# A change to a kernel

A Trainium2 kernel in raw Bass. Each change is traced through the code before it is run; then its result is given, and at the end why.

## The inputs

From the reference program:

~~~python
kernel_name = 'mk_macaron_d2_jaxref_r8_ec32c8'
~~~

The reference program's inputs, by name, type and shape:

~~~text
L0_attn_x: float32 [16, 256, 128]
L0_attn_Wq: float32 [128, 128]
L0_attn_Wk: float32 [128, 128]
L0_attn_Wv: float32 [128, 128]
L0_attn_Wbeta: float32 [16, 128]
L0_attn_bbeta: float32 [16]
L0_attn_Wmix: float32 [16, 128]
L0_attn_bmix: float32 [16]
L0_attn_Wgate: float32 [8, 128]
L0_attn_bgate: float32 [8]
L0_attn_Wout: float32 [128, 128]
L0_attn_bout: float32 [128]
L0_attn_ln_g: float32 [128]
L0_attn_ln_b: float32 [128]
L0_ffn_CB: float32 [128, 128]
L0_ffn_SCB: float32 [128]
L0_ffn_bias: float32 [128]
L1_attn_Wk: float32 [128, 128]
L1_attn_bk: float32 [128]
L1_attn_gk: float32 [128]
L1_attn_betak: float32 [128]
L1_attn_Wq: float32 [128, 128]
L1_attn_bq: float32 [128]
L1_attn_gq: float32 [128]
L1_attn_betaq: float32 [128]
L1_attn_Wv: float32 [128, 128]
L1_attn_bv: float32 [128]
L1_attn_gv: float32 [128]
L1_attn_betav: float32 [128]
L1_ffn_Wq: float32 [128, 128]
L1_ffn_bq: float32 [128]
L1_ffn_Wk: float32 [128, 128]
L1_ffn_bk: float32 [128]
L1_ffn_Wv: float32 [128, 128]
L1_ffn_bv: float32 [128]
L1_ffn_Wo: float32 [128, 128]
L1_ffn_bo: float32 [128]
L1_ffn_router_w: float32 [128, 1]
L1_ffn_router_b: float32 [1]
L1_ffn_W1: float32 [4, 128, 512]
L1_ffn_b1: float32 [4, 512]
L1_ffn_W2: float32 [4, 512, 128]
L1_ffn_b2: float32 [4, 128]
L1_ffn_ln1_g: float32 [128]
L1_ffn_ln1_b: float32 [128]
L1_ffn_ln2_g: float32 [128]
L1_ffn_ln2_b: float32 [128]
~~~

## The kernel

This version passes the check below. Parts that the changes do not touch are left out, as marked.

~~~python
from contextlib import ExitStack
import numpy as np
import concourse.bass as bass
from concourse import mybir
ALU = mybir.AluOpType
ACT = mybir.ActivationFunctionType
AX_X = mybir.AxisListType.X
F32 = mybir.dt.float32
BF16 = mybir.dt.bfloat16
I32 = mybir.dt.int32
P = 128
SEQS, T = 16, 256
TILES = SEQS * T // P
TP = 4
N = TP * P
PAIRS = TILES // TP
# ... lines 17 to 24 left out
PHASES = ("ffn", "linear", "ffn", "experts", "attn", "experts")
# ... lines 26 to 34 left out
PACK = {}
# ... lines 36 to 43 left out
def need(engine, sem, value):
    if not isinstance(value, int) or value > 0:
        engine.wait_ge(sem, value)
class Link:
    def __init__(self, engine, sem, index, per):
        self.engine, self.sem, self.start, self.per, self.k = engine, sem, index * per, per, 0
    def __call__(self, instruction):
        instruction.then_inc(self.sem, 1)
        self.k += 1
        need(self.engine, self.sem, self.start + self.k)
# ... lines 54 to 57 left out
def program(nc, x, pack, rows, w1, w2, out):
    with ExitStack() as ctx:
        def sb(name, shape, dt=F32, scope=ctx):
            return scope.enter_context(nc.sbuf_tensor(name, shape, dt))
        def sem(name):
            return ctx.enter_context(nc.semaphore(name))
# ... lines 64 to 66 left out
        X = sb("X", [P, TILES, P])
# ... lines 68 to 80 left out
        ve2 = sb("ve2", [P, TP])
        rs2 = sb("rs2", [P, TP])
# ... lines 83 to 97 left out
        with ExitStack() as early:
# ... lines 99 to 104 left out
            I1 = sb("I1", [P, 512], scope=early)
# ... lines 106 to 119 left out
            mx = sb("mx", [P, TP, H0], scope=early)
# ... lines 121 to 140 left out
            HG = sb("HG", [P, TP, P], scope=early)
# ... lines 142 to 174 left out
        EG = sb("EG", [P, TP, P])
# ... lines 176 to 186 left out
        setup_done = sem("setup_done")
# ... lines 188 to 194 stand in the diff
            rstd = sem("ffn_rstd")
# ... lines 196 to 244 left out
        class A:
# ... lines 246 to 279 left out
            mx = sem("heads_mx")
# ... lines 281 to 338 left out
        schedule, runs, xp = [], {}, 1
        for name in PHASES:
            schedule.append((name, runs.get(name, 0), xp))
            runs[name] = runs.get(name, 0) + 1
            xp += 1
        def token_stats(dve, src, st_, mv_, ve_, link, var_sem):
# ... lines 345 to 351 left out
            dve.tensor_scalar(ve_[:, :], mv_[:, :, 1], LN_EPS, None, ALU.add).then_inc(var_sem, 1)
        def token_norm(dve, src, dst, mv_, rs_):
# ... lines 354 to 368 stand in the diff
            for n in range(-1, first):
                step(n, n % 2, *stages(n))
# ... lines 371 to 389 stand in the diff
            sp.dma_start(W[:, :], pack).then_inc(w_loaded, 16)
            sp.dma_start(R[:, 0:2, :].rearrange("p r c -> p (r c)"),
                         rows[0:2 * P].partition_broadcast(P)).then_inc(w_loaded, 16)
            for n in range(PAIRS):
                sp.dma_start(X[:, TP * n:TP * n + TP, :],
                             x[N * n:N * n + N, :].rearrange("(t p) c -> p t c", p=P)).then_inc(x_loaded, 16)
            sp.dma_start(R[:, 2:, :].rearrange("p r c -> p (r c)"),
                         rows[2 * P:].partition_broadcast(P)).then_inc(rest_loaded, 16)
            for e in range(EXPERTS):
                sp.dma_start(W1[:, e, :], w1[e]).then_inc(rest_loaded, 16)
                sp.dma_start(W2[:, e, :, :], w2[e].rearrange("(k p) c -> p k c", p=P)).then_inc(rest_loaded, 16)
            def experts(run, xp):
                g8 = 8 * run
                def move_max(n, b, par):
                    written, loaded = (A.mwr0, A.mwr1)[b], (A.ml0, A.ml1)[b]
                    need(sp, (A.m0ev, A.m1ev)[b], n + (g8 + 1))
                    sp.dma_start(scr_m[b].rearrange("s h t -> h s t"), MH[b][:, :, :]).then_inc(written, 16)
                    need(sp, written, n * 16 + (16 * g8 + 16))
                    for a in range(2):
                        r = 64 * a + SLOTS * D1
                        sp.dma_start(QS[par][r:r + 2, b, :, :],
                                     scr_m[b].rearrange("s (g a) t -> a s g t", a=2)[a]).then_inc(loaded, 16)
                def load_parts(n, b, par):
                    for a in range(2):
                        for scr, dst in ((scr_q, QS), (scr_k, KS)):
# ... lines 415 to 421 stand in the diff
                    if pre:
                        need(sp, A.parts, n * 2 + (2 * g8 + 4))
                        need(sp, A.qkl0, n * 64 + 64 * (g8 + 1))
                        need(sp, A.qkl1, n * 64 + 64 * (g8 + 1))
                        for b in range(2):
                            h = slice(T * b, T * b + T)
                            for scr, pt, at, src in ((scr_q, PQ[0], 0, (0, 3)), (scr_q, PQ[0], 3, (0, 2)),
                                                     (scr_q, PQ[0], 5, (0, 1)), (scr_k, PQ[1], 0, (0, 0)),
                                                     (scr_k, PQ[1], 3, (1, 1)), (scr_k, PQ[1], 5, (2, 3))):
                                k = SLOTS - at if at == 5 else (3, 2)[at == 3]
                                if src[1] > src[0]:
                                    s = pt[:, src[0]:src[1], h]
                                else:
                                    s = over(pt[:, src[0]:src[0] + 1, h], [P, k, T])
                                sp.dma_start(scr[b, at:at + k].rearrange("s r t -> r s t"), s).then_inc(A.scr, 16)
                        need(sp, A.scr, n * 192 + 192 * (g8 + 2))
                        if att:
                            need(sp, A.s, n * 32 + (32 * g8 - 16))
                        load_parts(n + 1, 0, other)
                    if mx:
                        move_max(n, 0, par)
                    if pre:
                        if att:
                            need(sp, A.s, n * 32 + 32 * g8)
                        load_parts(n + 1, 1, other)
                if run == 0:
                    sp.wait_ge(A.ones, 1)
                    for b in range(2):
                        for a in range(2):
# ... lines 451 to 462 stand in the diff
        @block.gpsimd
        def _(pool):
# ... lines 465 to 467 left out
            def ffn(run, xp):
                def step(n, par, pre, mid, main):
# ... lines 470 to 482 stand in the diff
                        if post and i == 6:
                            power(L.var2, L.rstd2, n, ve2, rs2)
                        if post and i == 7:
                            need(pool, L.hn, n)
                            pool.tensor_tensor(HG[:, :, :], HN[:, :, :], row4("lng"), ALU.mult).then_inc(L.hg, 1)
                            need(pool, L.hg, n)
                            pool.tensor_tensor(HG[:, :, :], HG[:, :, :], row4("lnb"), ALU.add).then_inc(L.xd, 1)
                        if main:
                            j = n * 8 + i
                            need(pool, L.bcused, j * 3 + 2)
                            need(pool, L.scopied, j * 2 + 1)
                            need(pool, L.av, j - 1)
                            s = SS[i % 2][:, 256:512].rearrange("p (o t) -> p o t", o=1)
                            pool.tensor_tensor(A0[i % 2][:, 2:4, :],
                                               DD0[i % 2][:, 512:1024].rearrange("p (j t) -> p j t", j=2),
                                               over(s, [P, 2, T]), ALU.mult).then_inc(L.a1, 1)
                            need(pool, L.bcused, j * 3 + 3)
                            need(pool, L.scopied, j * 2 + 2)
                            s = SS[i % 2][:, 512:768].rearrange("p (h o t) -> p h o t", h=2, o=1)
# ... lines 502 to 516 stand in the diff
                    if mx:
                        need(pool, A.vev, c + 1)
                        need(pool, A.pv, c * 32 - 32)
                        bv = over(row("bv").rearrange("p (o h d) -> p o h d", o=1, h=H1), [P, TP, H1, D1])
                        pool.tensor_tensor(V1[par][:, :, :, 0:D1],
                                           VS[:, :, :].rearrange("p t (h d) -> p t h d", h=H1), bv,
                                           ALU.add).then_inc(A.vcopied, 1)
                    if pre:
                        for h in range(2):
                            need(pool, A.hi, c * 2 + (3 + h))
                            pool.tensor_tensor(qkr[h][:, :], qk32[h][:, :], PQ[h][:, 0, :],
                                               ALU.subtract).then_inc(A.r1, 1)
                    if fin:
                        power(E.var, E.rstd, c - 3, ve3, rs3)
                    if pre:
                        for h in range(2):
                            need(pool, A.mid, c * 2 + (3 + h))
                            pool.tensor_tensor(PQ[h][:, 2, :], qkr[h][:, :], PQ[h][:, 1, :],
# ... lines 535 to 545 stand in the diff
                        need(pool, A.zg, c - 1)
                        need(pool, E.acc, c * 4 - 15)
                        pool.tensor_tensor(XS[par][:, :, :], ZG[:, :, :], row4("ln1b"), ALU.add).then_inc(A.x1, 1)
                    if mx:
                        need(pool, A.norm, c + 1)
# ... lines 551 to 557 stand in the diff
                        pool.memset(V1[b][:, :, :, :], 0.0).then_inc(A.vzero, 1)
                    pool.wait_ge(A.vzero, 2)
# ... lines 560 to 566 stand in the diff
                    return over(R[:, k:k + 3, :].rearrange("p (o k) c -> p o (k c)", o=1), [P, TP, 3 * P])
                def step(n, par, pre, mid, main):
                    other = 1 - par
                    if pre:
                        power(V.var, V.rstd, n + 3, ve, rs)
                    if mid:
                        need(pool, V.norm12, n + 2)
                        w = KQV[other][:, :, :, :].rearrange("p t k c -> p t (k c)")
                        pool.tensor_tensor(w, w, rows3("agk"), ALU.mult).then_inc(V.g, 1)
# ... lines 576 to 588 stand in the diff
                pool.memset(VG[b][:, :, :, :], 0.0).then_inc(consts_done, 1)
# ... lines 590 to 594 left out
            run_phases(pool, {"ffn": ffn, "linear": linear, "experts": experts, "attn": attn})
        @block.scalar
        def _(act):
            def ffn(run, xp):
                def step(n, par, pre, mid, main):
# ... lines 600 to 609 stand in the diff
                            need(act, L.e0, n + 2)
                            act.activation(E1[:, :, :], E0[:, :, :], ACT.Exp).then_inc(L.e1, 1)
                        if (main, pre)[i == 7]:
# ... lines 613 to 619 left out
                        if (i == 0 and post) or (i == 4 and main):
# ... lines 621 to 646 left out
                        if pre and i == 6:
                            need(act, L.bT, n + 2)
                            bt = bank[7][:, :].rearrange("p (b t) -> p b t", b=2)
# ... lines 650 to 656 stand in the diff
# ... lines 657 to 659 left out
# ... lines 660 to 666 stand in the diff
# ... lines 667 to 672 left out
                    for i in range(SLOTS_H):
# ... lines 674 to 677 left out
                        if att:
# ... lines 679 to 696 left out
                        if kind == "W1" and (post, exp, fin)[lag - 2]:
                            relu(n - lag, e, k)
                        if (i == 1 and post) or (i in (9, 17, 25) and att):
                            copy_sums(i)
                        if pre and i == 16:
# ... lines 702 to 708 stand in the diff
                        need(act, V.turned, n + 3)
                        need(act, V.proj, n * 4 + 8)
                        act.activation(YVT[:, :], bank[0][:, :], ACT.Copy).then_inc(V.copied, 1)
                    if main:
                        for t in range(TP):
                            need(act, V.nmx, n * 2 + (1 + t // 2))
                            act.activation(PA[:, t, :], bank[5 + t // 2][:, (t % 2) * T:(t % 2) * T + T], ACT.Exp,
                                           bias=nmx[:, t:t + 1], accum_out=esum[:, t:t + 1]).then_inc(V.e, 1)
                        for u in range(2):
                            need(act, V.pT, n * 2 + (1 + u))
                            act.activation(PAT[u][:, :], bank[3 + u][:, :], ACT.Copy).then_inc(V.pc, 1)
                    if mid:
                        for h in range(2):
# ... lines 722 to 728 stand in the diff
        @block.tensor
        def _(pe):
            ident = wt("ident")
            def ffn(run, xp):
# ... lines 733 to 739 stand in the diff
                        last.then_inc(F.mm, 1)
                    if mid:
                        need(pe, F.norm, n + (8 * run + 2))
# ... lines 743 to 749 stand in the diff
# ... lines 750 to 779 left out
                def turn_sums(n, main, b):
                    for t in (2 * b, 2 * b + 1):
# ... lines 782 to 784 left out
                        elif main:
# ... lines 786 to 789 left out
                        for r in range(4):
# ... lines 791 to 797 stand in the diff
                        after = (n, i + 1, par) if i < 7 else (n + 1, 0, other)
                        after = after if (pre if i == 7 else main) else None
                        if post and i == 0:
                            turn_sums(n, main, 0)
                        if main:
                            decays(n, i, par, 2)
                        if after:
# ... lines 805 to 808 left out
                            scores(*after, 0)
                            decays(*after, 0)
# ... lines 811 to 851 left out
                        if pre and i == 6:
# ... lines 853 to 859 left out
                            for t in range(TP):
# ... lines 861 to 867 stand in the diff
# ... lines 868 to 902 left out
                def project(src, weight, done):
                    for t in range(TP):
# ... lines 905 to 911 stand in the diff
                        return n + (1 - lag + g8) if not isinstance(n, int) else min(max(n - lag + 1, 0), PAIRS) + g8
                    for i in range(SLOTS_H):
                        b, s = i // 16, i % 16
                        q = c * 32 + (i - 32)
                        if att:
# ... lines 917 to 926 left out
                        if mx:
# ... lines 928 to 936 left out
                            last.then_inc(A.mx, 1)
# ... lines 938 to 996 left out
                        if mx and i == 20:
# ... lines 998 to 1003 left out
                        if post and i == 26:
                            need(pe, A.m0ev, upto(0))
# ... lines 1006 to 1016 stand in the diff
                    if main:
                        need(pe, V.kqc, n * 2 + 2)
                        for t in range(TP):
                            last = pe.matmul(bank[5 + t // 2][:, (t % 2) * T:(t % 2) * T + T],
                                             kqT[0][:, t * P:(t + 1) * P],
                                             kqT[1][:, (t // 2) * T:(t // 2) * T + T], start=True, stop=True)
                            if t % 2:
                                last.then_inc(V.s, 1)
                    if pre:
                        need(pe, V.norm, n + 3)
                        for t in range(TP):
                            last = pe.transpose(bank[0][:, t * P:(t + 1) * P], YV[par][:, t, :], ident)
                        last.then_inc(V.turned, 1)
                        need(pe, V.copied, n + 3)
                        a0 = PACK["kqv"][0]
                        for t in range(TP):
                            need(pe, V.biased, n * 4 + (t + 7))
                            pe.matmul(bank[1 + t % 2][:, 0:3 * P], YVT[:, t * P:(t + 1) * P], W[:, a0:a0 + 3 * P],
                                      start=True, stop=True).then_inc(V.proj, 1)
                    if main:
                        need(pe, V.e, n * 4 + 4)
                        for u in range(2):
                            for t in range(TP):
                                last = pe.transpose(bank[3 + u][:, t * P:(t + 1) * P], PA[:, t, u * P:(u + 1) * P],
# ... lines 1041 to 1047 stand in the diff
                                                 KQV[par][:, 2 * (t // 2) + u, 2, :], start=(u == 0), stop=(u == 1))
                        last.then_inc(V.av, 1)
                    if mid:
                        need(pe, V.kqv, n + 2)
                        for h in range(2):
# ... lines 1053 to 1060 stand in the diff
        @block.vector
        def _(dve):
            def xs(n):
                return lambda t: X[:, bass.ds(n * TP + t, 1), :].rearrange("p o c -> p (o c)")
            def ffn(run, xp):
                def step(n, par, pre, mid, main):
                    if mid:
                        need(dve, F.rstd, n + (8 * run + 2))
# ... lines 1069 to 1075 stand in the diff
                    if main:
# ... lines 1077 to 1084 stand in the diff
                    for u in range(2):
                        need(dve, L.pt, n * 4 + (2 * b + u - 3))
                        last = dve.tensor_scalar(den[:, u, :], ps[u][:, :, D0], DEN_EPS, None, ALU.add)
# ... lines 1088 to 1096 left out
                    dve.tensor_tensor(YO[:, 2 * b:2 * b + 2, :].rearrange("p u (h e) -> p (u h) e", e=D0),
                                      pr[:, :, 0, :], pr[:, :, 1, :], ALU.add).then_inc(L.yo, 1)
                def scan(n, i, c):
# ... lines 1100 to 1105 left out
                    dve.tensor_tensor_scan(dst, bank[(3 * i + c) % 2][:, :], (I0 if c < 2 else I1)[:, :], 0.0,
                                           ALU.mult, ALU.add).then_inc(L.bcused, 1)
                def weigh(n, i):
# ... lines 1109 to 1111 left out
                    need(dve, L.av, j - 1)
# ... lines 1113 to 1119 stand in the diff
                        link_gate = Link(dve, L.link_gate, n + 1, 4)
                    if post:
# ... lines 1122 to 1128 stand in the diff
                            r = ROW["bmg"]
                            link_gate(dve.tensor_tensor(MG[:, :, :],
                                                        bank[7][:, 0:TP * 40].rearrange("p (t c) -> p t c", t=TP),
                                                        over(R[:, r:r + 1, 0:40], [P, TP, 40]), ALU.add))
                            mix = MG[:, :, 0:HJ].rearrange("p t (h j) -> p t h j", j=J0)
                            link_gate(dve.tensor_tensor(mx[:, :, :], mix[:, :, :, 0], mix[:, :, :, 1], ALU.max))
                            dve.tensor_tensor(E0[:, :, 0:HJ].rearrange("p t (h j) -> p t h j", j=J0), mix,
                                              over(mx[:, :, :].unsqueeze(3), [P, TP, H0, J0]), ALU.subtract)
                            dve.tensor_scalar(E0[:, :, HJ:40], MG[:, :, HJ:40], -1.0, None,
                                              ALU.mult).then_inc(L.e0, 1)
                        if main:
# ... lines 1140 to 1150 left out
                        if pre and i == 4:
                            need(dve, L.qx, n * 8 + 8)
                            need(dve, L.exp4, n * 4 + 6)
                            dve.scalar_tensor_tensor(out=qf[:, :], in0=ex[:, 0, :], scalar=1.0, in1=re[:, 0, :],
                                                     op0=ALU.min, op1=ALU.add).then_inc(L.qf, 1)
# ... lines 1156 to 1168 left out
                        if pre and i == 5:
                            need(dve, L.exp4, n * 4 + 8)
                            dve.scalar_tensor_tensor(out=kT[other][:, :], in0=ex[:, 1, :], scalar=1.0,
                                                     in1=re[:, 1, :], op0=ALU.min, op1=ALU.add).then_inc(L.qf, 1)
# ... lines 1173 to 1180 left out
                        if post and i == 5:
                            need(dve, L.wo, n)
                            need(dve, L.yr, n)
                            dve.tensor_tensor(HR[:, :, :], tiles(6), YR0[:, :, :], ALU.add).then_inc(L.hr, 1)
                            need(dve, L.hr, n)
                            token_stats(dve, lambda t: HR[:, t, :], st2, mv2, ve2, link_out, L.var2)
                        if post and i == 6:
                            need(dve, L.rstd2, n)
                            token_norm(dve, lambda t: HR[:, t, :], lambda t: HN[:, t, :], mv2, rs2).then_inc(L.hn, 1)
# ... lines 1190 to 1196 left out
                        if main and i == 7:
# ... lines 1198 to 1203 stand in the diff
                        link_post.close()
# ... lines 1205 to 1216 stand in the diff
                def split_max(c, b):
# ... lines 1218 to 1224 left out
                def take(n, e):
# ... lines 1226 to 1228 left out
                    dve.tensor_tensor(YB[:, :, :], tiles(7), row4(f"b2_{e}"), ALU.add).then_inc(E.yused, 1)
# ... lines 1230 to 1245 left out
                def moments(st_, mv_, ve_, link, var_sem):
# ... lines 1247 to 1250 left out
                    dve.tensor_scalar(ve_[:, :], mv_[:, :, 1], LN_EPS, None, ALU.add).then_inc(var_sem, 1)
# ... lines 1252 to 1256 left out
                def masks(n, par, acc):
# ... lines 1258 to 1262 left out
                    link(dve.tensor_reduce(key[0][:, :], KP[:, :, :], AX_X, ALU.add))
                    link(dve.tensor_scalar(key[0][:, :], key[0][:, :], row("rb")[:, 0:1], None, ALU.add))
# ... lines 1265 to 1271 left out
                    for e in range(EXPERTS):
# ... lines 1273 to 1279 stand in the diff
                        link_x = Link(dve, A.link_ln, c + 1, 2)
                    if post:
                        link_n, link_z = Link(dve, A.link_n, c - 2, 4), Link(dve, A.link_z, c - 2, 2)
                    if fin:
# ... lines 1284 to 1293 left out
                    for i in range(SLOTS_H):
                        b, s = i // 16, i % 16
                        if mx:
                            qt, a, g = s // 8, s % 2, s % 8 // 2 * 2
                            need(dve, A.mx, c * 32 + (i + 1))
                            h = 2 * g + a
                            dve.tensor_reduce(NM[:, 2 * b + qt, h:h + 3:2],
# ... lines 1301 to 1307 stand in the diff
                        if pre and i == 3:
# ... lines 1309 to 1311 left out
                        if pre and i == 9:
                            need(dve, A.q, c + 2)
                            need(dve, A.r1, c * 2 + 2)
                            dve.tensor_scalar(qk32[0][:, :], bank[6][:, :], wt("bq")[:, 0:1], SCALE, ALU.add,
                                              ALU.mult).then_inc(A.qev, 1)
                        if att and i == 2:
# ... lines 1318 to 1333 left out
                        if post and i == 14:
                            need(dve, A.wo, c - 1)
                            need(dve, A.yr, c - 1)
                            dve.tensor_tensor(Z[:, :, :], tiles(6), YR1[par][:, :, :], ALU.add).then_inc(A.z, 1)
# ... lines 1338 to 1347 left out
                        if post and i == 21:
                            scale(lambda t: Z[:, t, :], lambda t: ZN[:, t, :], mv2, rs2, (2, 3)).then_inc(A.zn, 1)
# ... lines 1350 to 1358 left out
                        if exp and i == 14:
                            take(n - 3, 0)
                        if fin and i == 15:
# ... lines 1362 to 1364 left out
                        if exp and i == 17:
                            gather(n - 3, other, 0)
                        if exp and i == 22:
                            take(n - 3, 1)
                        if exp and i == 23:
                            gather(n - 3, other, 1)
# ... lines 1371 to 1390 stand in the diff
                        need(dve, V.rstd12, n + 2)
# ... lines 1392 to 1399 left out
                    if main:
# ... lines 1401 to 1405 left out
                    if pre:
                        k = ROW["abk"]
                        need(dve, V.norm12, n + 2)
                        for t in range(TP):
                            need(dve, V.proj, n * 4 + (t + 9))
                            dve.tensor_tensor(RAW[:, t, :, :].rearrange("p k c -> p (k c)"), bank[1 + t % 2][:, 0:3 * P],
                                              R[:, k:k + 3, :].rearrange("p k c -> p (k c)"),
                                              ALU.add).then_inc(V.biased, 1)
# ... lines 1414 to 1419 left out
                        dve.tensor_tensor(mean12[:, :], st12[:, :, 1], st12[:, :, 4], ALU.add)
                        link(dve.tensor_tensor(var12[:, :], st12[:, :, 2], st12[:, :, 5], ALU.add))
                        dve.tensor_tensor(dif12[:, :], dif12[:, :], dif12[:, :], ALU.mult)
                        dve.tensor_scalar(mean12[:, :], mean12[:, :], 0.5, None, ALU.mult)
                        link(dve.tensor_scalar(var12[:, :], var12[:, :], 1.0 / P, LN_EPS, ALU.mult, ALU.add))
                        dve.scalar_tensor_tensor(out=ve12[:, :], in0=dif12[:, :], scalar=0.25, in1=var12[:, :],
                                                 op0=ALU.mult, op1=ALU.add).then_inc(V.var12, 1)
# ... lines 1427 to 1433 stand in the diff
                        need(dve, V.yx, n + 1)
                        for t in range(TP):
                            at = X[:, bass.ds(n * TP + t, 1), :].rearrange("p o c -> p (o c)")
# ... lines 1437 to 1444 stand in the diff
            link(dve.tensor_scalar(row("scb"), row("scb"), 0.5 / 127.0, None, ALU.mult))
            for t in (0, 2):
                dve.tensor_copy(I0[:, t * P:(t + 1) * P], wt("ident"))
            for t in range(TP):
                dve.tensor_copy(I1[:, t * P:(t + 1) * P], wt("ident"))
# ... lines 1450 to 1452 left out
            link(dve.tensor_tensor(rowsel[:, :], a, b, ALU.add))
            link(dve.tensor_tensor(rowsel[:, :], rowsel[:, :], c, ALU.add))
            link(dve.tensor_copy(SEL[:, :, :], over(rowsel[:, :].unsqueeze(2), [P, HJ, P])))
# ... lines 1456 to 1462 stand in the diff
    g = lambda k: np.asarray(a[k], dtype=f)
    pack = np.zeros((P, PACKED), f)
    def put(name, value):
        at, n = PACK[name]
        pack[:, at:at + n] = np.asarray(value).reshape(P, n)
# ... lines 1468 to 1513 left out
~~~

## The check

Each version is built for the chip and then run in the instruction-level simulator with its race detector on. The run must end, and the outputs must be finite and agree with the reference within bounds. A version can fail by a data race, a semaphore race, a deadlock, NaN or inf, wrong values, a read of memory that it has not written, or a refusal by the build. The simulator fills memory that was never written with NaN and refuses most reads of bytes that still belong to an earlier tile. The race detector takes semaphore waits and drains, with what follows from them, as order. Queue order serves between TensorE's matmuls and transposes, except in the row-tile case below; on another engine it does not order a compute instruction's write after an earlier compute instruction's read, whatever the distance. It also counts as data races, when nothing orders them, two engines on one PSUM bank and 32-partition quadrant, reads included; two matmuls from different row tiles of one tiling mode into one bank and quadrant; and two Pool instructions in which different Q7 cores both read or both write the same 16 partitions, the cores being counted from each operand's start partition. A wait on an engine's compute instruction covers its earlier compute instructions. Most reads of SBUF or PSUM bytes last written under another tensor's name are refused, padding included.

## Change 1, to the kernel above

~~~diff
--- before.py
+++ after.py
@@ -188,7 +188,9 @@
         setup_link = sem("setup_link")
         halved = sem("halved")
         consts_done = sem("consts_done")
-        x_done = sem("x_done")
+        x_even, x_odd = sem("x_even"), sem("x_odd")
+        x_of = [(x_even, x_odd)[k % 2] for k in range(len(PHASES) + 1)]
+        base = [(k + 1) // 2 * PAIRS for k in range(len(PHASES) + 1)]
         class F:
             link = sem("ffn_link")
             var = sem("ffn_var")
@@ -354,15 +356,18 @@
             for t in range(TP):
                 last = dve.tensor_scalar(dst(t), src(t), mv_[:, t, 0:1], rs_[:, t:t + 1], ALU.subtract, ALU.mult)
             return last
-        def linear_steps(engine, step):
+        LEADS = {"linear": {i: i - 2 for i in range(PAIRS - 1)}, "experts": {0: -2, 12: -1}}
+        def nothing(i):
+            pass
+        def linear_steps(engine, step, between):
             step(-1, 1, True, False, False)
             step(0, 0, True, True, False)
             with engine.Fori(0, PAIRS // 2 - 1) as it:
                 step(it * 2 + 1, 1, True, True, True)
                 step(it * 2 + 2, 0, True, True, True)
             step(PAIRS - 1, 1, False, True, True)
-            step(PAIRS, 0, False, False, True)
-        def experts_steps(engine, step):
+            step(PAIRS, 0, False, False, True, between)
+        def experts_steps(engine, step, between):
             def stages(n):
                 return [0 <= n - back < PAIRS for back in (-1, 0, 1, 2, 3, 4)]
             first, last = 4, PAIRS - 2
@@ -371,19 +376,39 @@
             with engine.Fori(0, (last - first) // 2) as it:
                 step(it * 2 + first, 0, *stages(first))
                 step(it * 2 + (first + 1), 1, *stages(first))
-            for n in range(last, PAIRS + 4):
+            for n in range(last, PAIRS + 3):
                 step(n, n % 2, *stages(n))
-        def short_steps(engine, step):
-            step(-2, 0, True, False, False)
-            step(-1, 1, True, True, False)
-            with engine.Fori(0, PAIRS // 2 - 1) as it:
-                step(it * 2, 0, True, True, True)
-                step(it * 2 + 1, 1, True, True, True)
-            step(PAIRS - 2, 0, False, True, True)
-            step(PAIRS - 1, 1, False, False, True)
+            step(PAIRS + 3, 1, *stages(PAIRS + 3), between)
+        def short_step(step, n):
+            step(n, n % 2, n + 2 < PAIRS, 0 <= n + 1 < PAIRS, 0 <= n)
+        def short_steps(engine, step, first):
+            for n in range(first, 0):
+                short_step(step, n)
+            if first <= 0:
+                with engine.Fori(0, PAIRS // 2 - 1) as it:
+                    step(it * 2, 0, True, True, True)
+                    step(it * 2 + 1, 1, True, True, True)
+            for n in range(max(first, PAIRS - 2), PAIRS):
+                short_step(step, n)
         def run_phases(engine, phases):
-            for name, run, xp in schedule:
-                phases[name](run, xp)
+            made, first = None, -2
+            for k, (name, run, xp) in enumerate(schedule):
+                step = made or phases[name](run, xp)
+                lead = LEADS.get(name, {}) if k + 1 < len(schedule) else {}
+                made = None
+                if lead:
+                    after, after_run, after_xp = schedule[k + 1]
+                    made = phases[after](after_run, after_xp)
+                def between(i):
+                    if i in lead:
+                        short_step(made, lead[i])
+                if name == "linear":
+                    linear_steps(engine, step, between)
+                elif name == "experts":
+                    experts_steps(engine, step, between)
+                else:
+                    short_steps(engine, step, first)
+                first = max(lead.values()) + 1 if lead else -2
         block = ctx.enter_context(nc.Block())
         @block.sync
         def _(sp):
@@ -415,7 +440,7 @@
                             sp.dma_start(dst[par][64 * a:64 * a + SLOTS * D1, b, :, :].rearrange("p g t -> p (g t)"),
                                          scr[b, :, 64 * a:64 * a + 64, :].rearrange("s (d g) t -> s d (g t)", d=D1)
                                          ).then_inc((A.qkl0, A.qkl1)[b], 16)
-                def step(n, par, pre, mx, att, post, exp, fin):
+                def step(n, par, pre, mx, att, post, exp, fin, between=nothing):
                     other = 1 - par
                     if att:
                         move_max(n - 1, 1, other)
@@ -451,12 +476,12 @@
                             r = 64 * a + SLOTS * D1
                             sp.dma_start(KS[b][r:r + 2, :, :, :].rearrange("p b g t -> p (b g t)"),
                                          ones[:, :]).then_inc(A.ready, 16)
-                experts_steps(sp, step)
+                experts_steps(sp, step, nothing)
             for name, run, xp in schedule:
                 if name == "experts":
                     experts(run, xp)
             with sp.Fori(0, PAIRS) as n:
-                sp.wait_ge(x_done, n + (8 * schedule[-1][2] + 1))
+                sp.wait_ge(x_of[-1], n + (base[-1] + 1))
                 sp.dma_start(out[bass.ds(n * N, N), :].rearrange("(t p) c -> p t c", p=P),
                              X[:, bass.ds(n * TP, TP), :]).then_inc(stored, 16)
             sp.wait_ge(stored, 16 * PAIRS)
@@ -470,13 +495,13 @@
                     if pre:
                         power(F.var, F.rstd, n + (8 * run + 3), ve, rs)
                     if mid:
-                        need(pool, x_done, n + (8 * xp - 6))
-                        need(pool, x_done, n + 8 * xp)
+                        need(pool, x_of[xp - 1], n + (base[xp - 1] + 2))
+                        need(pool, x_of[xp], n + base[xp])
                         pool.tensor_tensor(XB[1 - par][:, :, :], X[:, bass.ds((n + 1) * TP, TP), :], row4("qbias"),
                                            ALU.add).then_inc(F.xb, 1)
-                short_steps(pool, step)
+                return step
             def linear(run, xp):
-                def step(n, par, pre, main, post):
+                def step(n, par, pre, main, post, between=nothing):
                     if pre:
                         power(L.var, L.rstd, n + 2, ve, rs)
                     for i in range(8):
@@ -502,15 +527,16 @@
                             pool.tensor_tensor(A1[i % 2][:, :, :].rearrange("p (h j) t -> p h j t", h=2),
                                                DD1[i % 2][:, :].rearrange("p (h j t) -> p h j t", h=2, j=2),
                                                over(s, [P, 2, 2, P]), ALU.mult).then_inc(L.a1, 1)
+                        between(i)
                     if main:
                         need(pool, L.norm, n + 1)
                         need(pool, L.hr, n)
                         pool.tensor_tensor(YR0[:, :, :], Y0[par][:, :, :], row4("bout"), ALU.add).then_inc(L.yr, 1)
                 pool.wait_ge(rest_loaded, 16 * REST)
-                linear_steps(pool, step)
+                return step
             def experts(run, xp):
                 g8 = 8 * run
-                def step(n, par, pre, mx, att, post, exp, fin):
+                def step(n, par, pre, mx, att, post, exp, fin, between=nothing):
                     c = n + g8
                     if pre:
                         power(A.var, A.rstd, c + 2, ve, rs)
@@ -535,11 +561,13 @@
                                                ALU.subtract).then_inc(A.parts, 1)
                     if post:
                         power(A.var2, A.rstd2, c - 1, ve2, rs2)
+                    between(0)
                     if fin:
                         need(pool, E.norm, c - 3)
                         pool.tensor_tensor(EG[:, :, :], EN[:, :, :], row4("ln2g"), ALU.mult).then_inc(E.g, 1)
                         need(pool, E.g, c - 3)
                         pool.tensor_tensor(EG[:, :, :], EG[:, :, :], row4("ln2b"), ALU.add).then_inc(E.b, 1)
+                    between(12)
                     if post:
                         need(pool, A.zn, c - 1)
                         pool.tensor_tensor(ZG[:, :, :], ZN[:, :, :], row4("ln1g"), ALU.mult).then_inc(A.zg, 1)
@@ -551,7 +579,7 @@
                         need(pool, A.z, c - 1)
                         pool.tensor_tensor(YR1[par][:, :, :], Y1[par][:, :, :], row4("bo"), ALU.add).then_inc(A.yr, 1)
                 if run == 0:
-                    need(pool, x_done, 8 * xp)
+                    need(pool, x_of[xp - 1], base[xp - 1] + PAIRS)
                     pool.wait_ge(halved, 1)
                     pool.memset(ones[:, :], 1.0).then_inc(A.ones, 1)
                     for b in range(2):
@@ -560,7 +588,7 @@
                     for b in range(2):
                         pool.memset(V1[b][:, :, :, D1:D1 + 1], 1.0).then_inc(A.vzero, 1)
                     pool.wait_ge(A.vzero, 4)
-                experts_steps(pool, step)
+                return step
             def attn(run, xp):
                 def rows3(name):
                     k = ROW[name]
@@ -576,13 +604,13 @@
                         need(pool, V.g, n + 2)
                         pool.tensor_tensor(w, w, rows3("aek"), ALU.add).then_inc(V.kqv, 1)
                         need(pool, V.norm, n + 2)
-                        need(pool, x_done, n + 8 * xp)
+                        need(pool, x_of[xp], n + base[xp])
                         pool.tensor_tensor(YX[other][:, :, :], YV[other][:, :, :], X[:, bass.ds((n + 1) * TP, TP), :],
                                            ALU.add).then_inc(V.yx, 1)
                     if pre:
                         need(pool, V.var12, n + 3)
                         pool.tensor_tensor(rs12[:, :], ve12[:, :], half12[:, :], ALU.pow).then_inc(V.rstd12, 1)
-                short_steps(pool, step)
+                return step
             pool.memset(half12[:, :], -0.5).then_inc(consts_done, 1)
             pool.memset(half[:, :], -0.5).then_inc(consts_done, 1)
             for b in range(2):
@@ -600,10 +628,10 @@
                     if mid:
                         need(act, F.turned, n + (8 * run + 2))
                         act.activation(FYT[1 - par][:, :], bank[1 - par][:, :], ACT.Copy).then_inc(F.copied, 1)
-                short_steps(act, step)
+                return step
             def linear(run, xp):
                 hmask = wt("hmask")
-                def step(n, par, pre, main, post):
+                def step(n, par, pre, main, post, between=nothing):
                     other = 1 - par
                     for i in range(8):
                         if pre and i == 4:
@@ -650,7 +678,8 @@
                             act.activation(STK[other][:, :, 1:T], bt[:, :, 1:T], ACT.Copy).then_inc(L.stk, 1)
                             act.activation(STK[other][:, :, T + 1:T + P], bt[:, :, P + 1:T],
                                            ACT.Copy).then_inc(L.stk, 1)
-                linear_steps(act, step)
+                        between(i)
+                return step
             def experts(run, xp):
                 g8 = 8 * run
                 def relu(p, e, k):
@@ -660,7 +689,7 @@
                     b0 = PACK["b1"][0] + CH * e + k
                     act.activation(HB[e % 2][:, k, :], bank[5][:, :], ACT.Relu,
                                    bias=W[:, b0:b0 + 1]).then_inc(E.relu, 1)
-                def step(n, par, pre, mx, att, post, exp, fin):
+                def step(n, par, pre, mx, att, post, exp, fin, between=nothing):
                     c = n + g8
                     def copy_sums(i):
                         h, back = {9: (0, 2), 17: (1, 2), 25: (2, 2), 1: (3, 3)}[i]
@@ -702,7 +731,8 @@
                             need(act, A.v, c + 2)
                             need(act, A.vcopied, c + 1)
                             act.activation(VS[:, :, :], tiles(6), ACT.Copy).then_inc(A.vev, 1)
-                experts_steps(act, step)
+                        between(i)
+                return step
             def attn(run, xp):
                 def step(n, par, pre, mid, main):
                     if pre:
@@ -722,7 +752,7 @@
                             need(act, V.kqT, n * 2 + (3 + h))
                             need(act, V.s, n * 2 + 2)
                             act.activation(kqT[h][:, :], bank[3 + h][:, :], ACT.Copy).then_inc(V.kqc, 1)
-                short_steps(act, step)
+                return step
             act.wait_ge(w_loaded, 32)
             act.wait_ge(setup_done, 1)
             run_phases(act, {"ffn": ffn, "linear": linear, "experts": experts, "attn": attn})
@@ -733,7 +763,7 @@
                 def step(n, par, pre, mid, main):
                     if main:
                         need(pe, F.copied, n + (8 * run + 1))
-                        need(pe, x_done, n + (8 * xp - 1))
+                        need(pe, x_of[xp], n + (base[xp] - 1))
                         for t in range(TP):
                             last = pe.matmul(bank[2 + par][:, t * P:(t + 1) * P], FYT[par][:, t * P:(t + 1) * P],
                                              wt("cbt"), start=True, stop=True)
@@ -743,7 +773,7 @@
                         for t in range(TP):
                             last = pe.transpose(bank[1 - par][:, t * P:(t + 1) * P], FY[1 - par][:, t, :], ident)
                         last.then_inc(F.turned, 1)
-                short_steps(pe, step)
+                return step
             def linear(run, xp):
                 vm0 = PACK["vmg"][0]
                 def sums(j, seq, par, s):
@@ -791,7 +821,7 @@
                             last = pe.transpose(bank[6 + t % 2][:, r * P:(r + 1) * P],
                                                 OT0[b][:, r, (t % 2) * P:(t % 2) * P + P], ident)
                         last.then_inc(L.pt, 1)
-                def step(n, par, pre, main, post):
+                def step(n, par, pre, main, post, between=nothing):
                     other = 1 - par
                     for i in range(8):
                         j = n * 8 + i
@@ -861,7 +891,8 @@
                                 last = pe.matmul(bank[6][:, t * P:(t + 1) * P], YT0[:, t * P:(t + 1) * P],
                                                  W[:, vm0:vm0 + P], start=True, stop=True)
                             last.then_inc(L.vmg, 1)
-                linear_steps(pe, step)
+                        between(i)
+                return step
             def experts(run, xp):
                 g8 = 8 * run
                 def unit(p, kind, e, k):
@@ -905,7 +936,7 @@
                         last = pe.matmul(bank[6][:, t * P:(t + 1) * P], src[:, t * P:(t + 1) * P], weight,
                                          start=True, stop=True)
                     last.then_inc(done, 1)
-                def step(n, par, pre, mx, att, post, exp, fin):
+                def step(n, par, pre, mx, att, post, exp, fin, between=nothing):
                     c = n + g8
                     other = 1 - par
                     def upto(lag):
@@ -1006,11 +1037,12 @@
                             need(pe, A.z, c - 1)
                             need(pe, A.x1, c - 1)
                             turn(XS[par], E.turned)
-                need(pe, x_done, 8 * xp)
+                        between(i)
+                need(pe, x_of[xp - 1], base[xp - 1] + PAIRS)
                 if run == 0:
                     pe.wait_ge(A.ready, 64)
                     pe.wait_ge(rest_loaded, 16 * REST)
-                experts_steps(pe, step)
+                return step
             def attn(run, xp):
                 def step(n, par, pre, mid, main):
                     other = 1 - par
@@ -1041,7 +1073,7 @@
                                                     ident)
                             last.then_inc(V.pT, 1)
                         need(pe, V.pc, n * 2 + 2)
-                        need(pe, x_done, n + 8 * xp)
+                        need(pe, x_of[xp], n + base[xp])
                         for t in range(TP):
                             for u in range(2):
                                 last = pe.matmul(bank[7][:, t * P:(t + 1) * P], PAT[u][:, t * P:(t + 1) * P],
@@ -1053,8 +1085,7 @@
                             for t in range(TP):
                                 last = pe.transpose(bank[3 + h][:, t * P:(t + 1) * P], KQV[other][:, t, h, :], ident)
                             last.then_inc(V.kqT, 1)
-                need(pe, x_done, 8 * xp)
-                short_steps(pe, step)
+                return step
             pe.wait_ge(w_loaded, 32)
             pe.wait_ge(setup_done, 1)
             run_phases(pe, {"ffn": ffn, "linear": linear, "experts": experts, "attn": attn})
@@ -1069,7 +1100,7 @@
                         token_norm(dve, xs(n + 1), lambda t: FY[1 - par][:, t, :], mv, rs).then_inc(F.norm, 1)
                     if pre:
                         link = Link(dve, F.link, n + (8 * run + 2), 2)
-                        need(dve, x_done, n + (8 * xp - 5))
+                        need(dve, x_of[xp - 1], n + (base[xp - 1] + 3))
                         need(dve, F.norm, n + (8 * run + 2))
                         token_stats(dve, xs(n + 2), st, mv, ve, link, F.var)
                         link.close()
@@ -1077,8 +1108,8 @@
                         need(dve, F.mm, n + (8 * run + 1))
                         need(dve, F.xb, n + (8 * run + 1))
                         dve.tensor_tensor(X[:, bass.ds(n * TP, TP), :], tiles(2 + par), XB[par][:, :, :],
-                                          ALU.add).then_inc(x_done, 1)
-                short_steps(dve, step)
+                                          ALU.add).then_inc(x_of[xp], 1)
+                return step
             def linear(run, xp):
                 def finish_tiles(link, n, b, other):
                     ps = [bank[6 + u][:, :].rearrange("p (h e) -> p h e", e=32) for u in range(2)]
@@ -1113,7 +1144,7 @@
                     s = SS[i % 2][:, 0:256].rearrange("p (o t) -> p o t", o=1)
                     dve.tensor_tensor(A0[i % 2][:, 0:2, :], DD0[i % 2][:, 0:512].rearrange("p (j t) -> p j t", j=2),
                                       over(s, [P, 2, T]), ALU.mult).then_inc(L.a0, 1)
-                def step(n, par, pre, main, post):
+                def step(n, par, pre, main, post, between=nothing):
                     other = 1 - par
                     if pre:
                         link_ln, link_beta = Link(dve, L.link_ln, n + 1, 2), Link(dve, L.link_beta, n + 1, 7)
@@ -1122,7 +1153,7 @@
                         link_post, link_out = Link(dve, L.link_post, n - 1, 6), Link(dve, L.link_out, n - 1, 2)
                     for i in range(8):
                         if pre and i == 0:
-                            need(dve, x_done, n + (8 * xp - 6))
+                            need(dve, x_of[xp - 1], n + (base[xp - 1] + 2))
                             token_stats(dve, xs(n + 1), st, mv, ve, link_ln, L.var)
                         if pre and i == 4:
                             need(dve, L.mg, n + 2)
@@ -1198,6 +1229,7 @@
                             scan(n, i, 2)
                         if post and i == 1:
                             finish_tiles(link_post, n, 1, other)
+                        between(i)
                     if pre:
                         link_ln.close()
                     if post:
@@ -1205,12 +1237,12 @@
                         link_out.close()
                         need(dve, L.xd, n)
                         at = bass.ds((n - 1) * TP, TP)
-                        dve.tensor_tensor(X[:, at, :], X[:, at, :], HG[:, :, :], ALU.add).then_inc(x_done, 1)
+                        dve.tensor_tensor(X[:, at, :], X[:, at, :], HG[:, :, :], ALU.add).then_inc(x_of[xp], 1)
                 dve.wait_ge(rest_loaded, 16 * REST)
                 for name in ("ln2g", "ln2b"):
                     last = dve.tensor_scalar(row(name), row(name), 0.5, None, ALU.mult)
                 last.then_inc(halved, 1)
-                linear_steps(dve, step)
+                return step
             def experts(run, xp):
                 g8 = 8 * run
                 SCALE = float(D1) ** -0.5
@@ -1273,7 +1305,7 @@
                         last = dve.tensor_scalar(MK[par][:, e, :], key[2][:, :], float(e), None, ALU.is_equal)
                     last.then_inc(E.mask, 1)
                     link.close()
-                def step(n, par, pre, mx, att, post, exp, fin):
+                def step(n, par, pre, mx, att, post, exp, fin, between=nothing):
                     c = n + g8
                     other = 1 - par
                     if pre:
@@ -1301,7 +1333,7 @@
                                               bank[2 + i % 2][:, :].rearrange("p (u t) -> p u t", u=2), AX_X,
                                               ALU.max, negate=True).then_inc(A.red, 1)
                         if pre and i == 0:
-                            need(dve, x_done, n + (8 * xp - 6))
+                            need(dve, x_of[xp - 1], n + (base[xp - 1] + 2))
                             stats(xs(n + 1), st, link_x)
                         if pre and i == 1:
                             moments(st, mv, ve, link_x, A.var)
@@ -1371,20 +1403,21 @@
                         if fin and i == 25:
                             need(dve, E.b, c - 3)
                             at = bass.ds((n - 4) * TP, TP)
-                            dve.tensor_tensor(X[:, at, :], X[:, at, :], EG[:, :, :], ALU.add).then_inc(x_done, 1)
+                            dve.tensor_tensor(X[:, at, :], X[:, at, :], EG[:, :, :], ALU.add).then_inc(x_of[xp], 1)
                         if post and i == 27:
                             masks(n - 2, par, (c - 2) * 4 - 2)
                         if exp and i == 30:
                             take(n - 3, 2)
                         if exp and i == 31:
                             gather(n - 3, other, 2)
-                experts_steps(dve, step)
+                        between(i)
+                return step
             def attn(run, xp):
                 def step(n, par, pre, mid, main):
                     other = 1 - par
                     if pre:
                         link = Link(dve, V.link_ln, n + 2, 2)
-                        need(dve, x_done, n + (8 * xp - 5))
+                        need(dve, x_of[xp - 1], n + (base[xp - 1] + 3))
                         token_stats(dve, xs(n + 2), st, mv, ve, link, V.var)
                         link.close()
                     if mid:
@@ -1427,7 +1460,7 @@
                         link.close()
                     if main:
                         need(dve, V.e, n * 4 + 4)
-                        need(dve, x_done, n + 8 * xp)
+                        need(dve, x_of[xp], n + base[xp])
                         dve.reciprocal(rsum[:, :], esum[:, :]).then_inc(V.sumr, 1)
                         need(dve, V.sumr, n + 1)
                         need(dve, V.av, n + 1)
@@ -1437,8 +1470,8 @@
                             last = dve.scalar_tensor_tensor(out=at, in0=bank[7][:, t * P:(t + 1) * P],
                                                             scalar=rsum[:, t:t + 1], in1=YX[par][:, t, :],
                                                             op0=ALU.mult, op1=ALU.add)
-                        last.then_inc(x_done, 1)
-                short_steps(dve, step)
+                        last.then_inc(x_of[xp], 1)
+                return step
             dve.wait_ge(w_loaded, 32)
             link = Link(dve, setup_link, 0, 4)
             dve.memset(I0[:, :], 0.0)
@@ -1456,7 +1489,8 @@
             link.close()
             dve.tensor_copy(rs[:, :], I1[:, 0:TP]).then_inc(setup_done, 1)
             dve.wait_ge(x_loaded, 16 * PAIRS)
-            dve.tensor_copy(rs2[:, :], I1[:, 0:TP]).then_inc(x_done, 8)
+            dve.tensor_copy(rs2[:, :], I1[:, 0:TP]).then_inc(x_of[0], PAIRS)
+            dve.tensor_copy(rs2[:, :], I1[:, 0:TP]).then_inc(x_of[1], PAIRS)
             run_phases(dve, {"ffn": ffn, "linear": linear, "experts": experts, "attn": attn})
 def _lay_out(a):
     f = np.float32
~~~

### Trace

1. The hunks, in order:
   - `x_done` becomes `x_even`/`x_odd`, with lists `x_of` and `base`.
   - The steppers gain `LEADS`, `nothing`, `between`, `short_step` and `short_steps(engine, step, first)`, and `run_phases` is rewritten.
   - SP experts: takes `between` and passes `nothing`. The final store waits on `x_of[-1]`.
   - Pool: the ffn, experts and attn waits are re-based. Linear calls `between(i)`, experts `between(0)` and `between(12)`. Phase functions return `step`.
   - ACT: `between(i)` in linear and experts, `return step`.
   - PE: the same, re-based waits, and the attn entry wait is removed.
   - DVE: waits and increments are re-based, and `between(i)` is added.
   - Setup: two copies into `rs2`, each incrementing one parity semaphore by PAIRS.

2. Constants. `TILES = 16 * 256 // 128 = 32` and `PAIRS = 32 // 4 = 8`. There are six phases with xp 1 to 6. `x_of` for k = 0..6 is even, odd, even, odd, even, odd, even. `base` is 0, 8, 8, 16, 16, 24, 24.

3. Do the new counts match the old ones? Setup puts both semaphores at 8. Phase 1 takes odd 8 to 16, phase 2 even 8 to 16, phase 3 odd 16 to 24, phase 4 even 16 to 24, phase 5 odd to 32, phase 6 even to 32. A wait for pair j of phase k is `base[k] + j + 1`. The final store waits for even >= n + 25, which reaches 32 at n = 7. The DVE ffn `pre` wait, old `n + 8*xp - 5`, asks for pair n+2 of phase xp-1, and the new form `n + base[xp-1] + 3` asks for the same. All increments come from DVE. The numbering holds.

4. The two setup copies both write `rs2` on DVE:
   `dve.tensor_copy(rs2[:, :], ...).then_inc(x_of[0], PAIRS)`
   `dve.tensor_copy(rs2[:, :], ...).then_inc(x_of[1], PAIRS)`
   Is write after write on one queue ordered for the detector? The check's text speaks of a write after an earlier read, and the Trainium skill does not say how the detector treats two DVE writes. Both write the same value, and the first later writer, `power`, is on Pool behind `var2` from a later DVE instruction. This stays a possible complaint, not a certain one.

5. Ordinary stepping with `first = -2` (phase 1, ffn run 0). `range(-2, 0)` gives -2 and -1. `first <= 0` lets the Fori run, and three trips cover 0..5. `range(max(-2, 6), 8)` gives 6 and 7. `short_step` flags: n = -2 gives pre only, -1 gives pre and mid, 6 gives mid and main, 7 gives main only. These are the old flags.

6. Phase 2, linear, k = 1. `lead = {i: i - 2 for i in range(7)}` = {0:-2, 1:-1, 2:0, 3:1, 4:2, 5:3, 6:4}. `made` is the ffn step with run 1 and xp 3. The last linear step, n = 8, calls `between(i)` for i = 0..7, and slot 7 is not in the dict. So ffn steps -2..4 run inside it. Can DVE meet its own waits there? ffn step 4 `pre` needs even >= 4 + 8 + 3 = 15, seven linear pairs done. Linear step 7 has issued pair 6's update, so 15 is reached. Pair 7's increment comes only after the slot loop, which is why slot 7 could not hold step 5.

7. What runs afterwards? `first = max(lead.values()) + 1 = 5`. In phase 3, `step = made` and `short_steps(engine, step, 5)`:
   - `range(5, 0)` is empty.
   - `if first <= 0` is false, so no Fori.
   - `for n in range(max(first, PAIRS - 2), PAIRS)` is `range(max(5, 6), 8)`, which gives 6 and 7.
   Step 5 is never issued. Is it skipped on every engine? ffn runs through `run_phases` on Pool, ACT, PE and DVE with the same `LEADS`, so all four omit it.

8. What step 5 would have done: `pre` for pair 7 (stats, `F.var`, `F.rstd`), `mid` for pair 6 (norm, turn, copy, `F.xb`), `main` for pair 5 (`F.mm`, one increment of `x_of[3]`).

9. Counts for ffn run 1. `F.rstd` is raised once per `pre`. Run 0 made 8 (steps -2..5). Run 1 has `pre` at -2..4, seven more, total 15. Step 6 has mid true, and DVE executes `need(dve, F.rstd, n + (8 * run + 2))` = 6 + 8 + 2 = 16. Does anything else raise it in time? Only `power(F.var, F.rstd, ...)` in an ffn `pre`, and steps 6 and 7 have `n + 2 < 8` false. The schedule holds no third ffn phase. DVE stays at 16 against 15 for ever.

10. Independent view from PE: step 6 `main` needs `F.copied >= 6 + 8 + 1 = 15`. ACT raised it 8 times in run 0 and at mid steps -1..4 in run 1, six times, total 14. The ACT copy of step 6 needs `F.turned >= 16`, and PE has made 14 before step 6. PE waits on 15 first, so it stops too. Pool at step 6 `mid` needs odd >= 6 + 16 = 22, and odd holds 16 + 5 = 21. All four engines stop in step 6 and SP then starves.

11. The experts lead {0:-2, 12:-1}: `first = 0`, the Fori covers 0..5, and the tail covers 6 and 7. Nothing is lost there. In the last experts phase `k + 1 < len(schedule)` is false, so `lead` is empty. In the experts tail, attn step -2 needs odd counts `-2 + base[4] + 3`, read on `x_of[4]`, even >= 17, which is pair 0 of phase 4, finished long before. The early attn steps carry no main.

12. The led ffn steps in linear's tail use banks 0 to 3, while the tail's printed post work is on banks 6 and 7. No printed line puts the led steps' work and the tail's post work on one bank. Parts of the tail are left out.

13. Weighing. The missing step 5 follows from constants alone and stops every schedule in phase 3: DVE waits for `F.rstd` 16 where only 15 increments can be made. The repeated write to `rs2` is earlier but only a possible race. The forecast is a hang in the second ffn phase.

Verdict before the run: it deadlocks (chance of passing: 2 in 100).

### Result

The version failed with a data race.

~~~text
RaceCondition: Single-core race (core 0)
WRITE(rs2) without proper synchronization with prior op WRITE(rs2) which is DVE instruction #15, but this WRITE is only synchronized with DVE instructions through #13.
Prior Instruction I-14647 : DVE TensorCopy out=[dt.float32@rs2_set:[[4, 128], [1, 4]]] in=[dt.float32@I1_set:[[512, 128], [1, 4]]]  update:S[x_even]+=8
Current Instruction I-14648 : DVE TensorCopy out=[dt.float32@rs2_set:[[4, 128], [1, 4]]] in=[dt.float32@I1_set:[[512, 128], [1, 4]]]  update:S[x_odd]+=8
~~~

## Trying a fix

Step 4 left this open. DVE I-14648, which raises `x_odd` by 8, writes `rs2` after I-14647, which raises `x_even` by 8 and is DVE #15, but is synchronized only through #13. A DVE wait on `x_of[0]` must stand between them. Steps 7 and 9 name a further fault, mended too.

~~~diff
--- before.py
+++ after.py
@@ -389,5 +389,5 @@
                     step(it * 2, 0, True, True, True)
                     step(it * 2 + 1, 1, True, True, True)
-            for n in range(max(first, PAIRS - 2), PAIRS):
+            for n in range(first if first > 0 else PAIRS - 2, PAIRS):
                 short_step(step, n)
         def run_phases(engine, phases):
@@ -553,4 +553,6 @@
                             pool.tensor_tensor(qkr[h][:, :], qk32[h][:, :], PQ[h][:, 0, :],
                                                ALU.subtract).then_inc(A.r1, 1)
+                    between(0)
+                    between(12)
                     if fin:
                         power(E.var, E.rstd, c - 3, ve3, rs3)
@@ -562,5 +564,4 @@
                     if post:
                         power(A.var2, A.rstd2, c - 1, ve2, rs2)
-                    between(0)
                     if fin:
                         need(pool, E.norm, c - 3)
@@ -568,5 +569,4 @@
                         need(pool, E.g, c - 3)
                         pool.tensor_tensor(EG[:, :, :], EG[:, :, :], row4("ln2b"), ALU.add).then_inc(E.b, 1)
-                    between(12)
                     if post:
                         need(pool, A.zn, c - 1)
@@ -1491,4 +1491,5 @@
             dve.wait_ge(x_loaded, 16 * PAIRS)
             dve.tensor_copy(rs2[:, :], I1[:, 0:TP]).then_inc(x_of[0], PAIRS)
+            dve.wait_ge(x_of[0], PAIRS)
             dve.tensor_copy(rs2[:, :], I1[:, 0:TP]).then_inc(x_of[1], PAIRS)
             run_phases(dve, {"ffn": ffn, "linear": linear, "experts": experts, "attn": attn})
~~~

The wait orders both `rs2` writes, and the tail range now issues ffn step 5. Pool's `between` calls move ahead of `E.var` and `E.norm`: DVE's led attn steps wait at slots 0 and 12 for Pool's `V.rstd`, while DVE likely raises `E.norm` only at slot 15. That slot is left out. Led steps may also race on banks or buffers in left-out lines, or the move may itself deadlock. Passing is a little more likely than not. Chance of passing: 57 in 100.

The patched version passed the check.

The run confirms that the added wait closes the `rs2` race and that the version passes; it was not run on a chip. It cures the fault. "Must stand" is too strong: another tile for the second copy would serve too. No run tested the tail range or Pool hunks alone, and the Pool move guesses at left-out DVE lines. Pool's `E.var` work now stands behind both led attn steps.

## Why change 1 failed

The check's text decides: waits and drains count as order, and queue order serves between TensorE's matmuls and transposes, except in the row-tile case; it does not serve between these two DVE writes. Raising a semaphore is not waiting on it. Before the change a single copy had no partner.

By the code a chip would not be harmed by this pair: both copies write the same values. For this pair the added wait serves only the check. No chip run is shown.

For the skipped step, a tail must begin at the first step not yet issued: `max(first, PAIRS - 2)` does so only when that is step 6 or later, or when the loop ran.

The trace in hindsight. Step 4 found the exact pair and misjudged it: "This stays a possible complaint, not a certain one." It took the clause about a write after an earlier read as the whole rule. The preceding clauses admit waits and drains as order and exempt TensorE alone, so two adjacent DVE writes with no wait were already a certain race. The printed setup shows the precaution where one row is rewritten: `rowsel` is written inside a `link(...)`, which waits, before it is written again.

Step 13 then ranked the phase 3 hang above a fault that stands in setup, before `run_phases`. The arithmetic of steps 6 to 10 recounts correctly, but no run showed that hang, since the race was reported first.

Step 11 closed the experts lead on step coverage and the `x_of` counts alone, and its words "odd counts" are wrong, since `x_of[4]` is the even semaphore, as the same sentence then says. It never traced whether Pool's place for the led attn steps could block DVE. DVE's led step -2, in slot 0, waits for `V.proj`, which PE raises behind `V.norm`; that likely rests on Pool's `V.rstd`. Pool's `between(0)` stood behind `power(E.var, ...)` and its `between(12)` behind `need(pool, E.norm, c - 3)`, while the printed `fin` slots on DVE are 15 and 25. A second hang there is therefore likely, though the lines that raise `E.var` and `E.norm` are not printed. The patched version moves both calls forward.

To carry over. When a change duplicates a setup instruction to feed a second semaphore, check whether both copies write the same buffer. Under this check two overlapping writes on one engine other than TensorE need between them a wait that covers the first, or a drain, even when the values are equal, and such a setup race can be reported before a later hang.
